# A change to a kernel

A Trainium2 kernel in raw Bass for eight cores. Each change is traced through the code before it is run; then its result is given, and at the end why.

## The inputs

The reference program's inputs, by name, type and shape, before any split over the cores:

~~~text
L0_attn_x: float32 [4, 1024, 128]
L0_attn_ln_w: float32 [128]
L0_attn_ln_b: float32 [128]
L0_attn_W_in: float32 [128, 512]
L0_attn_conv_w: float32 [256, 1, 4]
L0_attn_conv_b: float32 [256]
L0_attn_W_xproj: float32 [256, 136]
L0_attn_W_dt: float32 [8, 256]
L0_attn_b_dt: float32 [256]
L0_attn_A_log: float32 [256, 64]
L0_attn_D: float32 [256]
L0_attn_W_out: float32 [256, 128]
L0_ffn_wqkv: float32 [2, 128, 1536]
L0_ffn_q_scale: float32 [2, 64]
L0_ffn_k_scale: float32 [2, 64]
L0_ffn_wo: float32 [2, 512, 128]
L0_ffn_ln_g: float32 [2, 128]
L0_ffn_ln_b: float32 [2, 128]
L0_ffn_w1: float32 [2, 128, 682]
L0_ffn_b1: float32 [2, 682]
L0_ffn_w2: float32 [2, 341, 128]
L0_ffn_b2: float32 [2, 128]
L0_c: float32 [4, 128]
L0_wmod: float32 [128, 768]
~~~

## The kernel

This version passes the check below. Parts that the changes do not touch are left out, as marked.

~~~python
from contextlib import ExitStack
import numpy as np
import concourse.bass as bass
from concourse import mybir
F32 = mybir.dt.float32
BF16 = mybir.dt.bfloat16
ALU = mybir.AluOpType
ACT = mybir.ActivationFunctionType
AX = mybir.AxisListType.X
P = 128
BATCHES = 4
CORES = 8
PARTS = CORES // BATCHES
L = 1024
BANK = 512
NC2 = L // BANK
D = 128
HALVES = 2
DI = HALVES * P
NS = 64
TAPS = 4
RANK = D // 16
GRP = 32
NG = 2 * NS // GRP
LAYERS = 2
HEADS = 8
DH = 64
WIN = 64
# ... lines 29 to 32 left out
FROWS = [min(P, HID - P * f) for f in range(FB)]
OWN = 9 * WIN
REACH = LAYERS * (WIN + 2)
HALO = 4
LIVE = OWN + HALO
WARM = L - LIVE
OFF = L - OWN
LW = LIVE // NC2
KEPT = L - OWN
assert OWN - REACH + HALO >= KEPT and LIVE % NC2 == 0
AW = OWN + WIN
CW = AW // NC2
A0 = L - AW
# ... lines 46 to 51 left out
CCOLS = [(WIN - HALO, CW), (CW, AW)]
FCOLS = [(WIN, CW), (CW, AW)]
TILES = BANK // P
T_BLOCKS = 4
T_PAIRS = T_BLOCKS // 2
TURNED = T_BLOCKS * P
UPRIGHT = LIVE - TURNED
# ... lines 59 to 71 left out
SILU = "silu_and_others"
# ... lines 73 to 76 left out
class Steps:
    def __init__(self, eng, sem):
        self.eng, self.sem, self.k = eng, sem, 0
    def done(self, inst):
        inst.then_inc(self.sem, 1)
        self.k += 1
        return self.k
    def wait(self, k=None):
        self.eng.wait_ge(self.sem, self.k if k is None else k)
# ... lines 86 to 97 left out
WO_BANKS = (5, 4)
W2_BANKS = (3, 5)
# ... lines 100 to 103 left out
def adaln_block(nc, x, vecs, W_in, conv_w, W_xproj, W_dt, A_log, W_out, wqkv, wo, w1, w2, wmod,
# ... lines 105 to 107 left out
    with ExitStack() as ctx:
        def sb(name, shape, dt=F32):
            return ctx.enter_context(nc.sbuf_tensor(name, shape, dt))
        def sem(name):
            return ctx.enter_context(nc.semaphore(name))
        ps = ctx.enter_context(nc.psum_tensor("ps", [P, 8, BANK], F32))
        def banks(first, n=NC2, rows=slice(0, P)):
            return ps[rows, first:first + n, :].rearrange("p a b -> p (a b)")
        ident = sb("ident", [P, P])
        ident16 = sb("ident16", [P, P], BF16)
        centre = sb("centre", [P, P])
        mean_col = sb("mean_col", [P, 1])
        ln_var = sb("ln_var", [P, NC2, CWIN])
        rstd = sb("rstd", [P, NC2, CWIN])
        minus_half = sb("minus_half", [P, 1])
        xT = sb("xT", [P, L])
        hres = sb("hres", [P, L])
        hf = sb("hf", [P, AW])
        lnA = sb("lnA", [P, L])
# ... lines 127 to 132 stand in the diff
        vec_s = sb("vec_s", [P, sum(VECS.values())])
        at, col = {}, 0
        for name, width in VECS.items():
            at[name], col = vec_s[:, col:col + width], col + width
        qv = at["qk"].rearrange("p (l a) -> p l a", a=4)
        b1s = at["b1"].rearrange("p (l a f) -> p l a f", a=2, f=FB)
        epsv = sb("epsv", [P, 5])
        heads = sb("heads", [P, 2, GRP])
        unhead = sb("unhead", [P, P])
        mask = sb("mask", [P, 2, BANK], BF16)
        ARENA = 35700
        arena = sb("arena", [P, ARENA])
# ... lines 145 to 152 left out
        zs = carve3(HALVES, LIVE)
        zt = carve3(T_BLOCKS, DI)
        gated_t = carve3(T_BLOCKS, DI)
# ... lines 156 to 209 left out
        hs = carve(AW)
        fs = carve(AW)
        gbuf = carve3(FB, CW)
        abuf = carve3(FB, CW)
        qbd = carve(PAIRS * (NWIN + 1) * P).rearrange("p (a w n) -> p a w n", a=PAIRS, w=NWIN + 1)
        kT = carve3(PAIRS, AW)
        vtok = carve3(NWIN, INNER)
        oT = carve3(PAIRS, OWN)
        qcos = carve3(2, CW)
        qsin = carve3(2, CW)
        qsq = carve3(SQUARES, CW)
        ex, pT, pr = (carve3(2, BANK) for _ in range(3))
        nlog = carve(CW)
        ninv = carve(CW)
        nrest = carve(CW)
        nmax = carve3(2, PAIRS)
        qinv = carve3(NWIN + 1, PAIRS)
        ssum = carve3(2, PAIRS)
# ... lines 228 to 241 stand in the diff
        b_in = [sem(f"b_in{k}") for k in range(ROWS_B)]
        mod_loads = [(wmod_s, wmod), (ident[:], k_ident)]
        x_in = [s["x0_in"], s["x1_in"]]
        mamba_loads = [(w_in, W_in),
                       (convw, conv_w[0:P].rearrange("d o k -> o (d k)").broadcast_to([P, P * TAPS])),
                       (conv_cols, conv_w[P:DI].rearrange("d o k -> d (o k)")),
                       (A, A_log.rearrange("(m p) n -> p m n", p=P)),
# ... lines 249 to 261 left out
        def table(act, name):
            act.sem_inc(s["marks"], 1)
            act.preload_act_table_set(name)
        block = ctx.enter_context(nc.Block())
        @block.sync
        def _(sp):
            for ch in range(NC2):
                sp.dma_start(xT[:, ch * BANK:(ch + 1) * BANK], x[:, ch * BANK:(ch + 1) * BANK]).then_inc(x_in[ch], 16)
            for dst, src in mod_loads:
                sp.dma_start(dst, src).then_inc(s["mod_in"], 16)
            for dst, src in mamba_loads:
                sp.dma_start(dst, src).then_inc(s["mamba_in"], 16)
            for dst, src in layer_loads(0):
                sp.dma_start(dst, src).then_inc(weights_in[0], 16)
            sp.dma_start(heads[:], k_heads).then_inc(s["consts_in"], 16)
            def b_load(G):
                sp.dma_start(B_row[G % ROWS_B], b_rows[G:G + 1].broadcast_to([P, L])).then_inc(b_in[G % ROWS_B], 16)
            sp.wait_ge(s["bc_ok"], NC2)
            sp.dma_start(b_rows, bc[0:NS]).then_inc(s["b_out"], 16)
            sp.dma_start(c_rows, bc[NS:2 * NS, WARM:T0]).then_inc(s["c_out"], 16)
# ... lines 282 to 285 left out
            sp.dma_start(C_up, c_rows.unsqueeze(0).broadcast_to([P, NS, UPRIGHT])).then_inc(s["c_in"], 16)
            for G in range(2, ROWS_B):
                b_load(G)
            for G in range(ROWS_B, NS):
                sp.wait_ge(s["dbu_ok"], G - ROWS_B + 1)
                sp.wait_ge(s["dbp_ok"], HALVES * (G - ROWS_B + 1))
                b_load(G)
            sp.wait_ge(s["batch_ok"], NC2)
            for dst, src in layer_loads(1):
                sp.dma_start(dst, src).then_inc(weights_in[1], 16)
            for l in range(LAYERS):
                sp.wait_ge(s["v_ok"], ATILES * (l + 1) + 2)
                sp.dma_start(vtok[0:WIN, 1:NWIN:2, :], vtok[WIN:P, 0:NWIN - 1:2, :]).then_inc(s["v_moved"], 16)
                sp.dma_start(vtok[WIN:P, 1:NWIN:2, :], vtok[0:WIN, 2:NWIN:2, :]).then_inc(s["v_moved"], 16)
            for ch, (c0, c1) in enumerate(FCOLS):
                sp.wait_ge(s["end_ok"], ch + 1)
                sp.dma_start(out[:, c0 - WIN:c1 - WIN], xT[:, A0 + c0:A0 + c1]).then_inc(s["stored"], 16)
            sp.wait_ge(s["stored"], 16 * NC2)
        @block.tensor
        def _(pe):
# ... lines 306 to 315 left out
            def deviations(src, waits):
                for ch in range(NC2):
                    pe.wait_ge(*waits[ch])
                    x_ch = src(ch)
                    pe.matmul(ps[:, 4 + ch, 0:x_ch.shape[1]], centre[:], x_ch, start=True, stop=True)\
                        .then_inc(s["ln_dev"], 1)
            def ln_variances(q):
                for ch in range(NC2):
                    pe.wait_ge(s["ln_sq"], NC2 * q + ch + 1)
                    variances(6 + ch, lnB, ch * BANK, LN_WIDTHS[q]).then_inc(s["ln_var_ps"], 1)
            def ln_roots(q):
                for ch in range(NC2):
                    pe.wait_ge(s["ln_rstd"], NC2 * q + ch + 1)
                    on_all_rows(6 + ch, ch, LN_WIDTHS[q]).then_inc(s["ln_bc"], 1)
            def chunk(ap, ch, width=BANK, first=0):
                return ap[:, first + ch * width:first + (ch + 1) * width]
# ... lines 332 to 359 left out
            for ch in range(NC2):
                pe.wait_ge(s["xn_ok"], ch + 1)
                pe.matmul(ps[:, 2 + ch, :], w_in[:, P:DI], chunk(xn, ch, first=TAPS - 1), start=True, stop=True)\
                    .then_inc(s["xi_ps"], 1)
# ... lines 364 to 366 left out
            for ch in range(NC2):
# ... lines 368 to 370 left out
                mm.then_inc(s["xc_ps"], 1)
            pe.wait_ge(s["conv_ok"], 1)
            for m in range(HALVES):
                for k in (1, 0):
                    pe.wait_ge(s["u_ok"], HALVES - k)
# ... lines 376 to 384 left out
            pe.wait_ge(s["ln_kept"], NC2 * 2)
            for ch in range(NC2):
                bc_rows(ch)
            pe.wait_ge(s["ln_bc"], NC2 * 2)
            pe.wait_ge(s["xn_ok"], NC2)
# ... lines 390 to 393 left out
            mm.then_inc(s["z_ps"], 1)
# ... lines 395 to 398 left out
            mm.then_inc(s["z_ps"], 1)
# ... lines 400 to 404 left out
            mm.then_inc(s["ct_ps"], 1)
# ... lines 406 to 416 left out
            mm.then_inc(s["y_acc"], 1)
            def turn_pair(G, k):
                bank = ps[:, HT_BANK if G < NS - 1 or k == 0 else 6, :]
                pe.wait_ge(s["h_ok"], HALVES * (G + 1))
                if G or k:
                    if G < NS - 1 or k == 0:
                        pe.wait_ge(s["ht_ok"], T_PAIRS * G + k)
                for b in range(2):
                    for m in range(HALVES):
                        tokens = slice(UPRIGHT + (2 * k + b) * P, UPRIGHT + (2 * k + b + 1) * P)
                        mm = pe.transpose(bank[:, b * DI + m * P:b * DI + (m + 1) * P], hst[G % STATES][:, m, tokens],
                                          ident[:])
                mm.then_inc(s["ht_ps"], 1)
            def sum_pair(G, k):
                pe.wait_ge(s["ht_ok"], T_PAIRS * G + k + 1)
                pe.matmul(ps[:, k, :], ident[:], turned_C[(T_PAIRS * G + k) % TURNS], start=False, stop=False,
                          skip_group_check=True).then_inc(s["yt_acc"], 1)
            def sum_upright(G):
                pe.wait_ge(s["hc_ok"], G + 1)
                pe.wait_ge(s["dbu_ok"], min(G + 5, NS))
                pe.matmul(ps[:, UP_BANK, 0:HALVES * UPRIGHT], ident[:], up_C[G % 2].rearrange("p a n -> p (a n)"),
                          start=False, stop=False, skip_group_check=True).then_inc(s["y_up"], 1)
            for G in range(NS):
                turn_pair(G, 0)
                if G:
                    sum_pair(G - 1, 1)
                    sum_upright(G - 1)
                turn_pair(G, 1)
# ... lines 445 to 452 stand in the diff
                    for m in range(HALVES):
                        mm = pe.transpose(ps[:, 7 - 4 * k, m * DI + b * P:m * DI + (b + 1) * P],
                                          gated_t[:, 2 * k + b, m * P:(m + 1) * P], ident[:])
                mm.then_inc(s["back_ps"], 1)
            for ch in range(NC2):
                pe.wait_ge(s["gated"], ch + 1)
                if ch == 0:
# ... lines 460 to 466 stand in the diff
            ln_roots(2)
            def project(l, st):
                ch, j = st // BLOCKS, st % BLOCKS
                c0, c1 = CCOLS[ch]
# ... lines 471 to 476 stand in the diff
                          start=True, stop=True).then_inc(s["qk_ps"], 1)
            def values(l, t):
                n = ATILES * l + t
                pe.wait_ge(s["v_ok"], n + 1)
                pe.matmul(ps[:, 6 + n % 2, :], hs[:, t * P:(t + 1) * P], w_qkv[l][:, 2 * INNER:],
                          start=True, stop=True).then_inc(s["v_ps"], 1)
            def norms(l, st):
# ... lines 484 to 492 left out
            def query_norms(l, ch):
                pe.wait_ge(s["norm_min"], NC2 * l + ch + 1)
                c0 = CCOLS[ch][0]
                for w in range(max(ch * CWIN, 1), (ch + 1) * CWIN):
                    cols = slice(w * WIN - c0, (w + 1) * WIN - c0)
# ... lines 498 to 502 left out
            def inverse(l, f):
                ch, hp = f // PAIRS, f % PAIRS
                pe.wait_ge(s["norm_min"], NC2 * l + ch + 1)
                rows = slice(hp * GRP, (hp + 1) * GRP)
# ... lines 507 to 533 left out
            def weigh(l, w):
# ... lines 535 to 539 left out
                for hp in range(PAIRS):
                    for h in range(2):
                        head = slice(hp * P + h * DH, hp * P + (h + 1) * DH)
                        mm = pe.matmul(ps[h * DH:(h + 1) * DH, 4, hp * WIN:(hp + 1) * WIN], vtok[:, w, head],
                                       pT[:, n % 2, head], start=True, stop=True, skip_group_check=True)
                mm.then_inc(s["o_ps"], 1)
            def ffn(l, what, ch, f):
                K = NC2 * l + ch
                c0, c1 = FCOLS[ch]
                width = c1 - c0
                if what == "wo":
                    pe.wait_ge(s["o_ok"], NWIN * l + c1 // WIN)
                    if K and ch == 0:
                        pe.wait_ge(s["f_in"], K)
                    for hp in range(PAIRS):
                        mm = pe.matmul(ps[:, WO_BANKS[ch], 0:width], w_o[l][:, hp, :], oT[:, hp, c0 - WIN:c1 - WIN],
                                       start=(hp == 0), stop=(hp == PAIRS - 1))
                    mm.then_inc(s["wo_ps"], 1)
                if what == "dev":
# ... lines 559 to 564 stand in the diff
                    pe.wait_ge(s["f_kept"], K + 1)
                    variances(5, fsq, 0, width).then_inc(s["f_var"], 1)
                if what == "norm":
                    pe.wait_ge(s["f_rstd"], K + 1)
                    on_all_rows(5, ch, width).then_inc(s["f_bc"], 1)
                if what == "ag":
                    rows, o = FROWS[f], f * P
# ... lines 572 to 578 stand in the diff
                        pe.wait_ge(s["ff_ok"], FB * K + before)
                    pe.matmul(ps[0:rows, a_bank, 0:width], w_1[l][:, o:o + rows], fin[:, c0:c1], start=True, stop=True)
                    pe.matmul(ps[0:rows, g_bank, 0:width], w_1[l][:, HID + o:HID + o + rows], fin[:, c0:c1],
                              start=True, stop=True).then_inc(s["ag_ps"], 1)
                if what == "w2":
                    for k, rows in enumerate(FROWS):
                        pe.wait_ge(s["ff_ok"], FB * K + k + 1)
                        mm = pe.matmul(ps[:, W2_BANKS[ch], 0:width], w_2[l][0:rows, k, :], abuf[0:rows, k, 0:width],
                                       start=(k == 0), stop=(k == FB - 1))
                    mm.then_inc(s["w2_ps"], 1)
# ... lines 589 to 591 left out
            for l in range(LAYERS):
# ... lines 593 to 628 left out
        def _(act):
            own = Steps(act, s["act_step"])
            def ln_squares(q):
                width = LN_WIDTHS[q]
                for ch in range(NC2):
                    act.wait_ge(s["ln_dev"], NC2 * q + ch + 1)
                    act.activation(lnB[:, ch * BANK:ch * BANK + width], ps[:, 4 + ch, 0:width],
                                   ACT.Square).then_inc(s["ln_sq"], 1)
            def ln_eps(q):
                tiles = len(blocks_of(LN_WIDTHS[q]))
                for ch in range(NC2):
                    act.wait_ge(s["ln_var_ps"], NC2 * q + ch + 1)
                    act.activation(ln_var[:, ch, 0:tiles], ps[:, 6 + ch, 0:tiles], ACT.Identity, bias=epsv[:, 0:1]).then_inc(s["ln_eps"], 1)
# ... lines 642 to 644 left out
            act.activation(silu_c[:], at["c"], ACT.Silu).then_inc(s["silu_c"], 1)
# ... lines 646 to 650 left out
            act.copy(w_xT, ps[0:RANK, 0, 0:DI]).then_inc(s["wxt_ok"], 1)
            act.wait_ge(s["wstep_ps"], 1)
            act.copy(w_step.rearrange("p a n -> p (a n)"), ps[:, 1, 0:HALVES * DI]).then_inc(s["wstep_ok"], 1)
            for m, src, ready in ((1, u[:, 1, :], (s["conv_ok"], 1)), (0, banks(0), (s["xc_ps"], NC2))):
                act.wait_ge(*ready)
                act.activation(u[:, m, :], src, ACT.Silu, bias=at["conv_b"][:, m:m + 1]).then_inc(s["u_ok"], 1)
            act.wait_ge(s["mamba_in"], 16 * len(mamba_loads))
            table(act, EXP)
            own.done(act.activation(A, A, ACT.Exp))
            own.wait()
            act.mul(A, A, -1.0).then_inc(s["a_ok"], 1)
            for m in range(HALVES):
                act.wait_ge(s["dt_ps"], m + 1)
                act.activation(spY[:, m, :], banks(2 - 2 * m), ACT.Abs, bias=at["b_dt"][:, m:m + 1])\
                    .then_inc(s["sp_abs"], 1)
                act.wait_ge(s["sp_abs"], m + 1)
                act.activation(spY[:, m, :], spY[:, m, :], ACT.Exp, scale=-1.0).then_inc(s["sp_y"], 1)
                act.wait_ge(s["sp_y"], m + 1)
                act.activation(spT[:, m, :], spY[:, m, :], ACT.Identity, scale=-0.25, bias=epsv[:, 4:5])\
                    .then_inc(s["sp_t"], 1)
                act.activation(banks(2 - 2 * m), banks(2 - 2 * m), ACT.Relu, bias=at["b_dt"][:, m:m + 1])\
                    .then_inc(s["sp_relu"], 1)
            act.wait_ge(s["sp_y"], HALVES)
# ... lines 674 to 684 stand in the diff
                if G:
                    act.wait_ge(s["h_ok"], HALVES * (G - 1) + m + 1)
                act.activation(decay(m), steps[:, m, :], ACT.Exp, scale=A[:, m, G:G + 1]).then_inc(s["da_ok"], 1)
            def turned_outputs(G, k):
                n = T_PAIRS * G + k
                bank = ps[:, HT_BANK if G < NS - 1 or k == 0 else 6, :]
                act.wait_ge(s["ht_ps"], n + 1)
                if n >= TURNS:
                    act.wait_ge(s["yt_acc"], n - TURNS + 1)
# ... lines 694 to 696 left out
                o.then_inc(s["ht_ok"], 1)
            act.wait_ge(s["sp_ok"], HALVES)
            act.wait_ge(s["zs_ok"], 2)
            act.wait_ge(s["ct_ok"], 1)
            table(act, EXP)
            act.wait_ge(s["a_ok"], 1)
            for m in range(HALVES):
                act.wait_ge(s["tail_ok"], m + 1)
                decays(0, m)
            decays(1, 0)
            for G in range(1, NS):
                decays(G, 1)
                turned_outputs(G - 1, 0)
# ... lines 710 to 719 stand in the diff
            act.copy(zs[:, :, UPRIGHT:UPRIGHT + 2 * P], ps[:, 7, :].rearrange("p (a n) -> p a n", a=HALVES))\
                .then_inc(s["gated"], 1)
            ln_squares(2)
            ln_eps(2)
            def squares(l, st):
                n = STEPS * l + st
                act.wait_ge(s["qk_ps"], n + 1)
# ... lines 727 to 730 left out
            def value_copy(l, t):
                n = ATILES * l + t
                act.wait_ge(s["v_ps"], n + 1)
                act.copy(vtok[:, 2 * t, :], ps[:, 6 + n % 2, :]).then_inc(s["v_ok"], 1)
# ... lines 735 to 746 left out
            def exps(l, w):
# ... lines 748 to 750 left out
                for hp in range(PAIRS):
                    cols = slice(hp * P, (hp + 1) * P)
# ... lines 753 to 755 left out
            def turned(l, w):
# ... lines 757 to 759 left out
                act.copy(pT[:, n % 2, :], ps[:, 2 + n % 2, :]).then_inc(s["pt_ok"], 1)
            def ffn(l, what, ch, f):
                K = NC2 * l + ch
                width = FCOLS[ch][1] - FCOLS[ch][0]
                if what == "dev":
                    act.wait_ge(s["f_dev"], K + 1)
                    act.activation(fsq[:, 0:width], ps[:, 5, 0:width], ACT.Square).then_inc(s["f_sq"], 1)
                if what == "var":
                    act.wait_ge(s["f_var"], K + 1)
                    tiles = len(blocks_of(width))
                    act.activation(ln_var[:, ch, 0:tiles], ps[:, 5, 0:tiles], ACT.Identity, bias=epsv[:, 0:1]).then_inc(s["f_eps"], 1)
                if what == "ag":
                    rows = FROWS[f]
                    act.wait_ge(s["ag_ps"], FB * K + f + 1)
                    if f == 0 and K:
                        act.wait_ge(s["ff_ok"], FB * K)
                    act.activation(gbuf[0:rows, f, 0:width], ps[0:rows, row_banks(ch, f, l == LAYERS - 1)[1], 0:width],
                                   ACT.Gelu, bias=b1s[0:rows, l, 1, f:f + 1]).then_inc(s["g_ok"], 1)
# ... lines 778 to 821 left out
        def _(dve):
            own = Steps(dve, s["vec_step"])
            def ln_cols(q, ch):
                return slice(ch * BANK, ch * BANK + LN_WIDTHS[q])
            def ln_keep(q):
                width = LN_WIDTHS[q]
                for ch in range(NC2):
                    dve.wait_ge(s["ln_sq"], NC2 * q + ch + 1)
                    dve.tensor_copy(lnA[:, ln_cols(q, ch)], ps[:, 4 + ch, 0:width]).then_inc(s["ln_kept"], 1)
            def ln_end(q, dst, scale, shift, inc, off=0, chunks=range(NC2)):
                n = LN_WIDTHS[q]
                for ch in chunks:
                    cols = ln_cols(q, ch)
                    dve.wait_ge(s["ln_kept"], NC2 * q + ch + 1)
                    dve.wait_ge(s["ln_bc"], NC2 * q + ch + 1)
                    own.done(dve.tensor_tensor(lnA[:, cols], lnA[:, cols], ps[:, 6 + ch, 0:n], ALU.mult))
                    own.wait()
                    part = dst[:, ch * n:(ch + 1) * n]
                    if ch == 0 and off:
                        own.done(dve.tensor_scalar(part, lnA[:, cols], scale, shift, ALU.mult, ALU.add))
                        own.wait()
                        dve.tensor_scalar(part[:, 0:off], part[:, 0:off], at["flag"], None, ALU.mult).then_inc(s[inc], 1)
                    else:
                        dve.tensor_scalar(part, lnA[:, cols], scale, shift, ALU.mult, ALU.add).then_inc(s[inc], 1)
# ... lines 846 to 851 left out
            dve.memset(epsv[:, 4:5], 1.0 / 3.0)
            dve.memset(xn[:, 0:TAPS - 1], 0.0).then_inc(s["consts_ok"], 1)
            ln_keep(0)
            dve.wait_ge(s["mod_ps"], 1)
            dve.tensor_copy(mod[:], ps[:, 0, 0:6]).then_inc(s["mod_sb"], 1)
            dve.wait_ge(s["mod_sb"], 1)
            for j in range(2):
# ... lines 859 to 864 stand in the diff
                own.done(dve.tensor_scalar(gtmp[:, j, 0:1], g, -1.0, None, ALU.mult))
                own.wait()
                own.done(dve.tensor_tensor(gtmp[:, j, 0:1], gtmp[:, j, 0:1], g, ALU.max))
                own.done(dve.tensor_scalar(gtmp[:, j, 1:2], g, 0.0, 2.0, ALU.is_ge, ALU.mult))
# ... lines 869 to 877 stand in the diff
                dve.tensor_tensor(w_taps[:, k, :], w_in[:, 0:P], cw[:, k, :], ALU.mult)
            for m in range(HALVES):
                own.done(dve.tensor_scalar(diagD[:, m, :], ident[:], at["D"][:, m:m + 1], None, ALU.mult))
            own.wait()
            dve.sem_inc(s["prep_ok"], 1)
            dve.tensor_copy(ident16[:], ident[:]).then_inc(s["ident16_ok"], 1)
            ln_keep(1)
            ln_end(1, xn[:, TAPS - 1:], at["ln_w"], at["ln_b"], "xn_ok", off=OFF)
            conv, xi = u[:, 1, :], banks(2)
            dve.wait_ge(s["xi_ps"], NC2)
            own.done(dve.tensor_scalar(conv, xi, conv_cols[:, TAPS - 1:TAPS], None, ALU.mult))
            for k in range(1, TAPS):
                own.wait()
                last = dve.scalar_tensor_tensor(conv[:, k:], xi[:, 0:L - k], conv_cols[:, TAPS - 1 - k:TAPS - k],
                                                conv[:, k:], ALU.mult, ALU.add)
                if k < TAPS - 1:
                    own.done(last)
                else:
                    last.then_inc(s["conv_ok"], 1)
            def series(m):
# ... lines 898 to 900 left out
                own.wait()
                own.done(dve.scalar_tensor_tensor(t, t, -0.5, y, ALU.add, ALU.mult))
                own.wait()
                own.done(dve.scalar_tensor_tensor(t, t, 1.0, y, ALU.add, ALU.mult))
            def step_sizes(m):
# ... lines 906 to 908 left out
                own.wait()
# ... lines 910 to 913 left out
                own.wait()
                dve.sem_inc(s["up_free"], 1)
            def tails(m):
                last = WARM - 1
                dve.memset(steps[:, m, last:WARM], 0.0)
                dve.tensor_tensor_scan(steps[:, m, last - 1::-1], epsv[:, 1:2].broadcast_to([P, last]),
                                       delta_w[:, m, last:0:-1], 0.0, ALU.mult, ALU.add).then_inc(s["tail_ok"], 1)
            def step_inputs(m):
                for d, first, last in ((delta_w[:, m, :], 0, WARM), (steps[:, m, WARM:OFF], WARM, OFF)):
                    dve.scalar_tensor_tensor(du[:, m, first:last], d, at["flag"], u[:, m, first:last], ALU.mult, ALU.mult)
                dve.tensor_tensor(du[:, m, OFF:], steps[:, m, OFF:], u[:, m, OFF:], ALU.mult).then_inc(s["du_ok"], 1)
            series(0)
            for ch in range(NC2):
                dve.wait_ge(s["bc_ps"], ch + 1)
                dve.tensor_copy(bc[:, ch * BANK:(ch + 1) * BANK], ps[:, 4 + ch, :]).then_inc(s["bc_ok"], 1)
# ... lines 929 to 936 left out
            own.wait()
            def early(G):
                dve.wait_ge(b_in[G % ROWS_B], 16 * (G // ROWS_B + 1))
                if G == 2:
                    dve.wait_ge(s["y_acc"], 1)
                if G > 4:
                    dve.wait_ge(s["y_up"], G - 4)
                row = B_row[G % ROWS_B][:, 0:EARLY].unsqueeze(1).broadcast_to([P, HALVES, EARLY])
                dve.tensor_tensor(dBu[G % 3][:, :, 0:EARLY], du_ps, row, ALU.mult).then_inc(s["dbu_ok"], 1)
            def reduce(G, m):
                dve.wait_ge(s["dbu_ok"], G + 1)
                dve.wait_ge(s["dbp_ok"], HALVES * G + m + 1)
                dve.wait_ge(s["da_ok"], HALVES * G + m + 1)
                warm = dBu[G % 3][:, m, 0:WARM]
                return own.done(dve.scalar_tensor_tensor(warm, decay(m)[:, 0:WARM], 1.0, warm, ALU.mult, ALU.mult,
                                                         accum_out=start[:, G % 2, m:m + 1]))
            def scan(G, m, summed):
                own.wait(summed)
                if G >= STATES:
                    dve.wait_ge(s["ht_ps"], T_PAIRS * (G - STATES + 1))
                    dve.wait_ge(s["hc_ok"], G - STATES + 1)
                dve.tensor_tensor_scan(hst[G % STATES][:, m, :], decay(m)[:, WARM:], dBu[G % 3][:, m, WARM:],
                                       start[:, G % 2, m:m + 1], ALU.mult, ALU.add).then_inc(s["h_ok"], 1)
            for G in range(2):
                early(G)
            for G in range(NS):
                summed = reduce(G, 0)
                if G + 2 < NS:
                    early(G + 2)
                scan(G, 0, summed)
# ... lines 967 to 977 stand in the diff
            dve.wait_ge(s["back_ps"], 2)
            dve.wait_ge(s["gated"], 1)
            dve.tensor_copy(zs[:, :, UPRIGHT + 2 * P:], ps[:, 3, :].rearrange("p (a n) -> p a n", a=HALVES))\
                .then_inc(s["gated"], 1)
# ... lines 982 to 987 stand in the diff
            dve.sem_inc(s["halves_ok"], 2)
# ... lines 989 to 999 stand in the diff
                ch, j = st // BLOCKS, st % BLOCKS
                n = STEPS * l + st
                t = 2 * (j // PAIRS)
                c0, c1 = CCOLS[ch]
                if st == 0:
                    dve.wait_ge(weights_ok[l], N_SCALED)
# ... lines 1006 to 1009 left out
                dve.tensor_tensor(qcos[:, st % 2, 0:c1 - c0], ps[:, st % 2, 0:c1 - c0], tables[l][:, t, c0:c1], ALU.mult)
                dve.tensor_tensor(qsin[:, st % 2, 0:c1 - c0], ps[:, 2 + st % 2, 0:c1 - c0], tables[l][:, t + 1, c0:c1],
                                  ALU.mult).then_inc(s["halves_ok"], 1)
            def norm_piece(l, ch, k):
# ... lines 1014 to 1018 left out
                if k == 1:
                    own.wait()
                    own.done(dve.tensor_tensor(t, t, y, ALU.mult))
                if k == 2:
                    own.wait()
                    own.done(dve.scalar_tensor_tensor(y, t, -3.0, y, ALU.add, ALU.mult))
                if k == 3:
                    own.wait()
                    dve.tensor_scalar(y, y, -0.5, 1e12, ALU.mult, ALU.min).then_inc(s["norm_min"], 1)
            def second_head(l, st):
                ch, j = st // BLOCKS, st % BLOCKS
                q0, (c0, c1) = FCOLS[ch][0], CCOLS[ch]
                rows, win = slice(DH, P), "p (w i) -> p w i"
                dve.wait_ge(s["qbd_ok"], 1)
                dve.wait_ge(s["halves_ok"], STEPS * l + st + 3)
                dve.tensor_tensor(qbd[rows, j, q0 // WIN:c1 // WIN, WIN:],
                                  qcos[rows, st % 2, q0 - c0:c1 - c0].rearrange(win, i=WIN),
                                  qsin[rows, st % 2, q0 - c0:c1 - c0].rearrange(win, i=WIN), ALU.add).then_inc(s["q_ok"], 1)
# ... lines 1037 to 1041 left out
            def scaled(l, f):
                ch, hp = f // PAIRS, f % PAIRS
                c0, c1 = CCOLS[ch]
# ... lines 1045 to 1047 left out
                dve.tensor_tensor(kk, kk, ps[:, 6 + f % 2, 0:c1 - c0], ALU.mult).then_inc(s["k_ok"], 1)
            def row_max(l, w):
# ... lines 1050 to 1054 left out
                own.wait()
                dve.tensor_tensor(m, m, qinv[:, w + 1, :], ALU.mult).then_inc(s["max_ok"], 1)
            def row_sum(l, w):
                n = NWIN * l + w
                dve.wait_ge(s["exp_ok"], n + 3)
                dve.tensor_reduce(ssum[:, n % 2, :], ex[:, n % 2, :].rearrange("p (a j) -> p a j", j=P),
                                  AX, ALU.add).then_inc(s["sum_ok"], 1)
# ... lines 1062 to 1066 left out
            def head_out(l, w):
                dve.wait_ge(s["o_ps"], NWIN * l + w + 3)
                dve.tensor_copy(oT[:, :, w * WIN:(w + 1) * WIN],
                                ps[:, 4, 0:PAIRS * WIN].rearrange("p (a i) -> p a i", i=WIN)).then_inc(s["o_ok"], 1)
            def ffn(l, what, ch, f):
                K = NC2 * l + ch
                c0, c1 = FCOLS[ch]
# ... lines 1074 to 1084 stand in the diff
                if what == "norm":
                    dve.wait_ge(s["f_kept"], K + 1)
# ... lines 1087 to 1095 stand in the diff
                    dve.wait_ge(s["g_ok"], FB * K + f + 1)
                    if f == 0 and K:
                        dve.wait_ge(s["w2_ps"], K)
                    dve.scalar_tensor_tensor(abuf[0:rows, f, 0:width],
                                             ps[0:rows, row_banks(ch, f, l == LAYERS - 1)[0], 0:width],
                                             b1s[0:rows, l, 0, f:f + 1], gbuf[0:rows, f, 0:width], ALU.add, ALU.mult)\
# ... lines 1102 to 1119 stand in the diff
                        scaled(l, f)
                    if st < STEPS:
                        halves(l, st)
                    if 0 < (st - 1) % BLOCKS + 1 <= PAIRS and st:
                        second_head(l, st - 1)
                    for k in DVE_NORM_AT.get(st, ()):
                        norm_piece(l, 0, k)
# ... lines 1127 to 1156 left out
        def _(pool):
            def layer_norm(q):
                tiles = len(blocks_of(LN_WIDTHS[q]))
                for ch in range(NC2):
                    pool.wait_ge(s["ln_eps"], NC2 * q + ch + 1)
                    pool.tensor_tensor(rstd[:, ch, 0:tiles], ln_var[:, ch, 0:tiles],
                                       minus_half[:, 0:1].broadcast_to([P, tiles]), ALU.pow)\
                        .then_inc(s["ln_rstd"], 1)
            pool.memset(minus_half[:], -0.5).then_inc(s["pool_step"], 1)
            pool.wait_ge(s["pool_step"], 1)
# ... lines 1167 to 1170 left out
                layer_norm(q)
            pool.wait_ge(weights_in[0], 16 * N_LOADS)
            pool.wait_ge(s["xn_ok"], NC2)
            for a in range(2):
                pool.tensor_copy(head_halves(w_rot[0])[:, :, a, :], head_halves(w_qkv[0])[:, :, 1 - a, :])\
                    .then_inc(weights_ok[0], 1)
            for t in range(4):
# ... lines 1178 to 1183 stand in the diff
                    if G >= 3:
                        pool.wait_ge(s["h_ok"], HALVES * (G - 3) + m + 1)
                    pool.tensor_tensor(dBu[G % 3][:, m, EARLY:], du[:, m, EARLY:], B_row[G % ROWS_B][:, EARLY:], ALU.mult)\
                        .then_inc(s["dbp_ok"], 1)
            def upright_outputs(G):
                pool.wait_ge(s["h_ok"], HALVES * (G + 1))
                if G >= 2:
                    pool.wait_ge(s["y_up"], G - 1)
                row = C_up[:, G, :].unsqueeze(1).broadcast_to([P, HALVES, UPRIGHT])
                pool.tensor_tensor(up_C[G % 2], hst[G % STATES][:, :, 0:UPRIGHT], row, ALU.mult).then_inc(s["hc_ok"], 1)
# ... lines 1194 to 1196 left out
            pool.wait_ge(s["y_acc"], 1)
# ... lines 1198 to 1203 left out
            pool.wait_ge(s["hc_ok"], NS)
# ... lines 1205 to 1209 left out
            def raw(l, st):
                ch, j = st // BLOCKS, st % BLOCKS
                hp, n = j % PAIRS, STEPS * l + st
                c0, c1 = CCOLS[ch]
# ... lines 1214 to 1217 left out
                else:
                    q0, rows, win = FCOLS[ch][0], slice(0, DH), "p (w i) -> p w i"
# ... lines 1220 to 1224 left out
            def probs(l, w):
# ... lines 1226 to 1228 left out
                pool.tensor_tensor(pr[:, n % 2, :].rearrange("p (a j) -> p a j", j=P),
                                   ex[:, n % 2, :].rearrange("p (a j) -> p a j", j=P),
                                   srec[:, n % 2, :].unsqueeze(2).broadcast_to([P, PAIRS, P]),
                                   ALU.mult).then_inc(s["prob_ok"], 1)
            def ffn(l, what, ch, f):
                K = NC2 * l + ch
                width = FCOLS[ch][1] - FCOLS[ch][0]
                if what == "var":
                    tiles = len(blocks_of(width))
                    pool.wait_ge(s["f_eps"], K + 1)
                    pool.tensor_tensor(rstd[:, ch, 0:tiles], ln_var[:, ch, 0:tiles],
                                       minus_half[:, 0:1].broadcast_to([P, tiles]), ALU.pow)\
                        .then_inc(s["f_rstd"], 1)
# ... lines 1242 to 1269 left out
        for f, rows in enumerate(FROWS):
# ... lines 1271 to 1276 left out
def constants(part):
    ident = np.eye(P, dtype=np.float32)
# ... lines 1279 to 1287 left out
    own = np.where(j <= i, np.float32(0), no)
# ... lines 1289 to 1315 left out
    for core in range(CORES):
# ... lines 1317 to 1330 left out
    for core in range(CORES):
# ... lines 1332 to 1338 left out
~~~

## The check

Each version is built for the chip and then run in the instruction-level simulator with its race detector on. The run must end, and the outputs must be finite and agree with the reference within bounds. A version can fail by a data race, a semaphore race, a deadlock, NaN or inf, wrong values, a read of memory that it has not written, or a refusal by the build. The simulator fills memory that was never written with NaN and refuses most reads of bytes that still belong to an earlier tile.

## Change 1, to the kernel above

~~~diff
--- before.py
+++ after.py
@@ -127,6 +127,7 @@
         lnB = sb("lnB", [P, L])
         fin = sb("fin", [P, AW])
         mod = sb("mod", [P, 6])
+        early_mod = sb("early_mod", [P, 2])
         gate = sb("gate", [P, 2])
         gtmp = sb("gtmp", [P, 2, 2])
         silu_c = sb("silu_c", [P, 1])
@@ -228,14 +229,14 @@
         srec = carve3(2, PAIRS)
         fdev, fsq = lnB[:, 0:CW], lnB[:, BANK:BANK + CW]
         names = """consts_in centre_in x0_in x1_in vecs_in warm_up mod_in mamba_in attn_in silu_c mod_ps mod_sb consts_ok prep_ok a_ok
-            ln_dev ln_sq ln_var_ps ln_eps ln_rstd ln_bc ln_kept hres_ok xn_ok xi_ps conv_ok xc_ps z_ps u_ok zs_ok
+            ln_dev ln_sq ln_var_ps ln_eps ln_rstd ln_bc ln_kept hres_ok gate_ok xn_ok xi_ps conv_ok xc_ps z_ps u_ok zs_ok
             wxt_ps wxt_ok wstep_ps wstep_ok bc_ps bc_ok b_out c_out c_in dt_ps sp_abs sp_y sp_t sp_relu sp_ok du_ok up_free up_acc
-            ct_ps ct_ok dbu_ok dbp_ok tail_ok da_ok h_ok hc_ok y_acc ht_ps ht_ok yt_acc y_up silu_z gated gated_t back_ps gated_up
+            ct_ps ct_ok dbu_ok dbp_ok tail_ok da_ok h_ok hc_ok y_acc ht_ps ht_ok yt_acc y_up gated gated_t back_ps gated_up
             mix_ps x1_ok batch_ok
             ident16_ok qbd_ok w0_in w1_in w0_ok w1_ok hs_ok v_ps v_ok v_moved qk_ps sq_ok ss_ps halves_ok raw_ok
             norm_log norm_exp norm_min inv_ps qcol_ps q_ok k_ok
             sim_ps max_ok exp_ok sum_ok rsum_ok prob_ok pt_ps pt_ok o_ps o_ok wo_ps attn_ok fs_ok
-            f_dev f_sq f_kept f_var f_eps f_rstd f_bc f_norm f_in ag_ps g_ok ff_ok w2_ps f_out
+            f_dev f_sq f_kept f_var f_eps f_rstd f_bc f_norm f_in rest_sum rest_ok ag_ps g_ok ff_ok w2_ps f_out
             end_ok stored
             vec_step act_step pool_step marks""".split()
         s = {n: sem(n) for n in names}
@@ -445,8 +446,7 @@
                 sum_pair(G, 0)
             sum_pair(NS - 1, 1)
             sum_upright(NS - 1)
-            for ch in range(NC2):
-                pe.matmul(ps[:, 4 + ch, 0:LW], ident[:], chunk(hres, ch, LW, WARM), start=True, stop=False)
+            pe.wait_ge(s["h_ok"], HALVES * NS)
             for k in range(T_PAIRS):
                 pe.wait_ge(s["gated_t"], k + 1)
                 for b in range(2):
@@ -460,7 +460,7 @@
                     pe.wait_ge(s["gated_up"], 1)
                 for m in range(HALVES):
                     mm = pe.matmul(ps[:, 4 + ch, 0:LW], w_out[:, m, :], chunk(zs[:, m, :], ch, LW),
-                                   start=False, stop=(m == HALVES - 1))
+                                   start=(m == 0), stop=(m == HALVES - 1))
                 mm.then_inc(s["mix_ps"], 1)
             deviations(lambda ch: chunk(xT, ch, CW, A0), [(s["x1_ok"], ch + 1) for ch in range(NC2)])
             ln_variances(2)
@@ -471,6 +471,8 @@
                 col = (j // PAIRS) * INNER + (j % PAIRS) * P
                 if j == 0:
                     pe.wait_ge(s["hs_ok"], NC2 * l + ch + 1)
+                if j == 1 and l:
+                    pe.wait_ge(s["f_out"], NC2 * (l - 1) + ch + 2)
                 pe.wait_ge(s["halves_ok"], STEPS * l + st + 1)
                 pe.matmul(ps[:, st % 2, 0:c1 - c0], w_qkv[l][:, col:col + P], hs[:, c0:c1], start=True, stop=True)
                 pe.matmul(ps[:, 2 + st % 2, 0:c1 - c0], w_rot[l][:, col:col + P], hs[:, c0:c1],
@@ -559,6 +561,8 @@
                     pe.wait_ge(s["fs_ok"], K + 1)
                     if ch:
                         pe.wait_ge(s["f_in"], K)
+                    else:
+                        pe.wait_ge(s["attn_ok"], K + 1)
                     pe.matmul(ps[:, 5, 0:width], centre[:], fs[:, c0:c1], start=True, stop=True).then_inc(s["f_dev"], 1)
                 if what == "var":
                     pe.wait_ge(s["f_sq"], K + 1)
@@ -572,7 +576,10 @@
                     a_bank, g_bank = row_banks(ch, f, l == LAYERS - 1)
                     pe.wait_ge(s["f_in"], K + 1)
                     if f == 0 and K:
-                        pe.wait_ge(s["f_out"], K + 1)
+                        if K <= NC2 * (LAYERS - 1):
+                            pe.wait_ge(s["f_out"], K + 1)
+                        else:
+                            pe.wait_ge(s["end_ok"], K - NC2 * (LAYERS - 1))
                     apart = row_banks(ch, 1, l == LAYERS - 1) != row_banks(ch, 0, l == LAYERS - 1)
                     before = f - 1 if apart else f
                     if before > 0:
@@ -674,11 +681,12 @@
             table(act, LOG)
             for m in range(HALVES):
                 act.activation(spL[:, m, :], spY[:, m, :], ACT.Ln, bias=epsv[:, 1:2]).then_inc(s["sp_ok"], 1)
+            table(act, SILU)
             act.wait_ge(s["z_ps"], 1)
-            act.copy(zt.rearrange("p a n -> p (a n)"), banks(6)).then_inc(s["zs_ok"], 1)
+            act.activation(zt.rearrange("p a n -> p (a n)"), banks(6), ACT.Silu).then_inc(s["zs_ok"], 1)
             act.wait_ge(s["z_ps"], 2)
-            act.copy(zs[:, :, 0:UPRIGHT], ps[:, 4, 0:HALVES * UPRIGHT].rearrange("p (a n) -> p a n", a=HALVES))\
-                .then_inc(s["zs_ok"], 1)
+            act.activation(zs[:, :, 0:UPRIGHT], ps[:, 4, 0:HALVES * UPRIGHT].rearrange("p (a n) -> p a n", a=HALVES),
+                           ACT.Silu).then_inc(s["zs_ok"], 1)
             act.wait_ge(s["ct_ps"], 1)
             act.copy(C_cols.rearrange("p a n -> p (a n)"), ps[:, 5, 0:T_BLOCKS * NS]).then_inc(s["ct_ok"], 1)
             def decays(G, m):
@@ -710,10 +718,6 @@
                 if G + 1 < NS:
                     decays(G + 1, 0)
                 turned_outputs(G - 1, 1)
-            table(act, SILU)
-            act.activation(zt.rearrange("p a n -> p (a n)"), zt.rearrange("p a n -> p (a n)"), ACT.Silu)\
-                .then_inc(s["silu_z"], 1)
-            act.activation(zs[:, :, 0:UPRIGHT], zs[:, :, 0:UPRIGHT], ACT.Silu).then_inc(s["silu_z"], 1)
             for k in range(T_PAIRS):
                 turned_outputs(NS - 1, k)
             act.wait_ge(s["back_ps"], 1)
@@ -859,6 +863,8 @@
                 one = mod[:, 1 + 3 * j:2 + 3 * j]
                 own.done(dve.tensor_scalar(one, one, 1.0, None, ALU.add))
             own.wait()
+            for j in range(2):
+                dve.tensor_scalar(early_mod[:, j:j + 1], mod[:, 3 + j:4 + j], at["flag"], None, ALU.mult)
             ln_end(0, hres, mod[:, 1:2], mod[:, 0:1], "hres_ok")
             for j in range(2):
                 g = mod[:, 2 + 3 * j:3 + 3 * j]
@@ -869,9 +875,9 @@
                 own.wait()
                 own.done(dve.tensor_scalar(gtmp[:, j, 0:1], gtmp[:, j, 0:1], 0.25, None, ALU.max))
                 own.wait()
-                own.done(dve.scalar_tensor_tensor(gate[:, j:j + 1], gtmp[:, j, 1:2], -1.0, gtmp[:, j, 0:1],
-                                                  ALU.add, ALU.mult))
-            own.wait()
+                dve.scalar_tensor_tensor(gate[:, j:j + 1], gtmp[:, j, 1:2], -1.0, gtmp[:, j, 0:1],
+                                         ALU.add, ALU.mult).then_inc(s["gate_ok"], 1)
+            dve.wait_ge(s["gate_ok"], 2)
             dve.wait_ge(s["mamba_in"], 16 * len(mamba_loads))
             cw = convw.rearrange("p (d k) -> p k d", k=TAPS)
             for k in range(TAPS):
@@ -967,11 +973,11 @@
                 summed = reduce(G, 1)
                 scan(G, 1, summed)
             for k in range(T_PAIRS):
-                dve.wait_ge(s["silu_z"], 1)
+                dve.wait_ge(s["zs_ok"], 1)
                 dve.wait_ge(s["yt_acc"], T_PAIRS * (NS - 1) + k + 1)
                 dve.tensor_tensor(gated_t[:, pair_of(k), :].rearrange("p a n -> p (a n)"), ps[:, k, :],
                                   zt[:, pair_of(k), :].rearrange("p a n -> p (a n)"), ALU.mult).then_inc(s["gated_t"], 1)
-            dve.wait_ge(s["silu_z"], 2)
+            dve.wait_ge(s["zs_ok"], 2)
             dve.wait_ge(s["y_up"], NS)
             dve.tensor_tensor(zs[:, :, 0:UPRIGHT], ps[:, UP_BANK, 0:HALVES * UPRIGHT].rearrange("p (a n) -> p a n", a=HALVES),
                               zs[:, :, 0:UPRIGHT], ALU.mult).then_inc(s["gated_up"], 1)
@@ -982,6 +988,7 @@
             for ch in range(NC2):
                 cols = slice(WARM + ch * LW, WARM + (ch + 1) * LW)
                 dve.wait_ge(s["mix_ps"], ch + 1)
+                dve.wait_ge(s["pool_step"], 3)
                 dve.scalar_tensor_tensor(xT[:, cols], ps[:, 4 + ch, 0:LW], gate[:, 0:1], xT[:, cols],
                                          ALU.mult, ALU.add).then_inc(s["x1_ok"], 1)
             ln_keep(2)
@@ -989,11 +996,28 @@
             for name in ("k_ok", "f_out", "o_ok"):
                 dve.sem_inc(s[name], 1)
             dve.memset(hs[DH:P, 0:1], 0.0)
-            def shift(ch):
-                c0, c1 = ch * CW, (ch + 1) * CW
-                dve.tensor_copy(hs[0:DH, c0:c1], hf[0:DH, c0:c1])
-                c0 = max(c0, 1)
-                dve.tensor_copy(hs[DH:P, c0:c1], hf[DH:P, c0 - 1:c1 - 1]).then_inc(s["hs_ok"], 1)
+            dve.memset(fs[DH:P, 0:WIN + 1], 0.0)
+            def shifted(ch, make, dst, inc):
+                c0, c1 = ch
+                make(dst[0:DH, c0:c1], slice(0, DH), c0, c1)
+                last = min(c1, AW - 1)
+                make(dst[DH:P, c0 + 1:last + 1], slice(DH, P), c0, last).then_inc(s[inc], 1)
+            def block_norm(ch):
+                n, cols = CW, ln_cols(2, ch)
+                dve.wait_ge(s["ln_kept"], NC2 * 2 + ch + 1)
+                dve.wait_ge(s["ln_bc"], NC2 * 2 + ch + 1)
+                own.done(dve.tensor_tensor(lnA[:, cols], lnA[:, cols], ps[:, 6 + ch, 0:n], ALU.mult))
+                own.wait()
+                def scaled_norm(out, rows, a, b):
+                    at0 = ch * BANK - ch * CW
+                    if a < WIN:
+                        dve.tensor_scalar(out[:, 0:WIN - a], lnA[rows, at0 + a:at0 + WIN], early_mod[rows, 1:2],
+                                          early_mod[rows, 0:1], ALU.mult, ALU.add)
+                        out, a = out[:, WIN - a:], WIN
+                    return dve.tensor_scalar(out, lnA[rows, at0 + a:at0 + b], mod[rows, 4:5], mod[rows, 3:4],
+                                             ALU.mult, ALU.add)
+                shifted((ch * CW, (ch + 1) * CW), scaled_norm, hs, "hs_ok")
+                scaled_norm(hf[:, ch * CW:(ch + 1) * CW], slice(0, P), ch * CW, (ch + 1) * CW).then_inc(s["batch_ok"], 1)
             def second_heads(n):
                 return n // BLOCKS * PAIRS + min(n % BLOCKS, PAIRS) if n > 0 else 0
             def halves(l, st):
@@ -1074,11 +1098,11 @@
                 width = c1 - c0
                 if what == "wo":
                     dve.wait_ge(s["wo_ps"], K + 1)
-                    dve.tensor_tensor(hf[:, c0:c1], hf[:, c0:c1], ps[:, WO_BANKS[ch], 0:width], ALU.add).then_inc(s["attn_ok"], 1)
-                    dve.wait_ge(s["attn_ok"], K + 1)
-                    dve.tensor_copy(fs[0:DH, c0:c1], hf[0:DH, c0:c1])
-                    a, b = c0 + (ch > 0), min(c1 + 1, AW)
-                    dve.tensor_copy(fs[DH:P, a:b], hf[DH:P, a - 1:b - 1]).then_inc(s["fs_ok"], 1)
+                    def attended(out, rows, a, b):
+                        return dve.tensor_tensor(out, hf[rows, a:b], ps[rows, WO_BANKS[ch], a - c0:b - c0], ALU.add)
+                    shifted((c0, c1), attended, fs, "fs_ok")
+                    dve.wait_ge(s["fs_ok"], K + 1)
+                    attended(hf[:, c0:c1], slice(0, P), c0, c1).then_inc(s["attn_ok"], 1)
                 if what == "dev":
                     dve.wait_ge(s["f_sq"], K + 1)
                     dve.tensor_copy(fdev[:, 0:width], ps[:, 5, 0:width]).then_inc(s["f_kept"], 1)
@@ -1087,9 +1111,18 @@
                     dve.wait_ge(s["f_bc"], K + 1)
                     dve.tensor_tensor(fdev[:, 0:width], fdev[:, 0:width], ps[:, 5, 0:width], ALU.mult)\
                         .then_inc(s["f_norm"], 1)
+                    if l == LAYERS - 1:
+                        dve.wait_ge(s["attn_ok"], K + 1)
+                        rest = hf[:, c0:c1]
+                        dve.tensor_scalar(rest, rest, at["b2"][:, l:l + 1], gate[:, 1:2], ALU.add, ALU.mult)\
+                            .then_inc(s["rest_sum"], 1)
                     dve.wait_ge(s["f_norm"], K + 1)
                     dve.tensor_scalar(fin[:, c0:c1], fdev[:, 0:width], at["ln_g"][:, l:l + 1],
                                       at["ln_b2"][:, l:l + 1], ALU.mult, ALU.add).then_inc(s["f_in"], 1)
+                    if l == LAYERS - 1:
+                        dve.wait_ge(s["rest_sum"], ch + 1)
+                        own_cols = xT[:, A0 + c0:A0 + c1]
+                        dve.tensor_tensor(own_cols, own_cols, hf[:, c0:c1], ALU.add).then_inc(s["rest_ok"], 1)
                 if what == "ag":
                     rows = FROWS[f]
                     dve.wait_ge(s["ag_ps"], FB * K + f + 1)
@@ -1102,18 +1135,21 @@
                         .then_inc(s["ff_ok"], 1)
                 if what == "w2":
                     dve.wait_ge(s["w2_ps"], K + 1)
-                    dve.scalar_tensor_tensor(hf[:, c0:c1], ps[:, W2_BANKS[ch], 0:width], at["b2"][:, l:l + 1], hf[:, c0:c1],
-                                             ALU.add, ALU.add).then_inc(s["f_out"], 1)
-                    dve.wait_ge(s["f_out"], K + 2)
+                    dve.wait_ge(s["attn_ok"], K + 1)
                     if l < LAYERS - 1:
-                        shift(ch)
+                        def layer_out(out, rows, a, b):
+                            return dve.scalar_tensor_tensor(out, ps[rows, W2_BANKS[ch], a - c0:b - c0],
+                                                            at["b2"][rows, l:l + 1], hf[rows, a:b], ALU.add, ALU.add)
+                        shifted((c0, c1), layer_out, hs, "hs_ok")
+                        dve.wait_ge(s["hs_ok"], NC2 + K + 1)
+                        layer_out(hf[:, c0:c1], slice(0, P), c0, c1).then_inc(s["f_out"], 1)
                     else:
-                        dve.scalar_tensor_tensor(xT[:, A0 + c0:A0 + c1], hf[:, c0:c1], gate[:, 1:2],
+                        dve.wait_ge(s["rest_ok"], ch + 1)
+                        dve.scalar_tensor_tensor(xT[:, A0 + c0:A0 + c1], ps[:, W2_BANKS[ch], 0:width], gate[:, 1:2],
                                                  xT[:, A0 + c0:A0 + c1], ALU.mult, ALU.add).then_inc(s["end_ok"], 1)
             for ch in range(NC2):
-                ln_end(2, hf, mod[:, 4:5], mod[:, 3:4], "batch_ok", off=WIN, chunks=(ch,))
-                dve.wait_ge(s["batch_ok"], ch + 1)
-                shift(ch)
+                block_norm(ch)
+            dve.wait_ge(s["batch_ok"], NC2)
             for l in range(LAYERS):
                 for st in range(STEPS + 1):
                     for f in SCALED_AT.get(st, ()):
@@ -1178,6 +1214,12 @@
                 pool.tensor_tensor(tables[0][:, t, :], tables[0][:, t, :], qv[:, 0, t:t + 1].broadcast_to([P, AW]),
                                    ALU.mult).then_inc(weights_ok[0], 1)
             pool.wait_ge(weights_ok[0], N_SCALED)
+            pool.wait_ge(s["gate_ok"], 1)
+            pool.wait_ge(s["ln_dev"], NC2 * 2)
+            pool.tensor_tensor(hres[:, WARM:], hres[:, WARM:], gate[:, 0:1].broadcast_to([P, LIVE]), ALU.mult)\
+                .then_inc(s["pool_step"], 1)
+            pool.wait_ge(s["pool_step"], 2)
+            pool.tensor_tensor(xT[:, WARM:], xT[:, WARM:], hres[:, WARM:], ALU.add).then_inc(s["pool_step"], 1)
             def inject(G):
                 pool.wait_ge(b_in[G % ROWS_B], 16 * (G // ROWS_B + 1))
                 for m in range(HALVES):
~~~

### Trace

1. Hunks in order.
- New SBUF `early_mod` [P, 2].
- Semaphores: `gate_ok`, `rest_sum`, `rest_ok` in, `silu_z` out.
- PE: the two hres matmuls into banks 4 and 5 go, a wait on `h_ok` comes in, and the mix matmul gets `start=(m == 0)`.
- PE: `project` waits on `f_out` at `j == 1`; `dev` with ch 0 waits on `attn_ok`; `ag` with K=3 waits on `end_ok`.
- ACT: Silu is applied when zt and zs leave PSUM; the late Silu pair and its table load go.
- DVE: `early_mod` is written, gates signal `gate_ok`, gating waits on `zs_ok`, and x1 waits for `pool_step` 3.
- DVE: `shift` becomes `shifted`/`block_norm`; fs gets a memset; `wo`, `norm` and `w2` are rewritten over hf, hs, fs and xT.
- Pool: hres is scaled by the gate and added to xT.

2. `early_mod`. It is `mod[:, 3+j] * flag` for j=0,1, issued after `own.wait()`, which covers the "+1" on mod column 4. Column 0 is the masked shift and column 1 the masked scale. Its first reader is `block_norm`, thousands of DVE instructions later. Is a wait missing? The Trainium skill says a DVE read straight after a write can be stale. Here the `own.wait()` calls in `ln_end(0)` wait for later instructions of this strict FIFO queue, so the write has landed.

3. Gate. Both gate instructions drop `own.done`, so `own.k` does not count them, and later waits stay reachable. `dve.wait_ge(s["gate_ok"], 2)` replaces the `own.wait()`. Pool needs only gate column 0, and `gate_ok` 1 can only come from j=0.

4. ACT Silu. The order becomes LOG, Ln twice, `table(act, SILU)`, zt (`zs_ok` 1), zs (`zs_ok` 2), the C_cols copy, then the waits and `table(act, EXP)`. Does Exp run under the wrong set? `decays` comes after the EXP load. The late copy of zs is a plain copy, the turned outputs (lines left out) a plain copy or a scaled one, and `ln_squares(2)` uses Square; the Trainium skill says cheap functions sit in every set. Later loads lie in lines left out; code that formerly ran after SILU needed its own loads for Ln and Exp too.
DVE reads zt after `zs_ok` 1 and zs after `zs_ok` 2, and ACT's two increments come in order. Nothing in print waits on `silu_z` any more.

5. Pool sum. hres[:, 444:1024] *= gate, then xT[:, 444:1024] += hres. Who else reads hres? The PE deviations of q=1 raise `ln_dev` to 4, and Pool waits for `NC2 * 2` = 4. The removed PE matmul was the late reader in print. xT is read by the deviations of q=0, which also precede `ln_dev` 4 and had waited for the x DMAs. So Pool's writes follow both.
The second Pool instruction waits for `pool_step` 2; the memset gave 1, the first product gives 2, the sum gives 3. Lines 1167 to 1170 and 1205 to 1209 are left out, and no other printed line raises `pool_step`. DVE waits for 3 before x1. The value is x + g·h + g·mix, which equals the old g·(h+mix) + x.
Does Pool block a producer it needs? `gate_ok` and `ln_dev` 4 come from DVE and PE before any inject, so there is no cycle.

6. Mix matmul. For each ch, m=0 starts and m=1 stops in bank 4 or 5. Nothing accumulates from before, so the clear is right. The old start at this place was also `start=True`, with no printed access of those banks between. The `h_ok` wait for 128 was already met in `turn_pair(63, 0)`.

7. `block_norm`. ch 0: `at0` = 0, columns 0..64 use `early_mod` and 64..320 use mod. The upper half goes to hs[64:128, 1:321]; its `out[:, 0:64]` is columns 1..64. ch 1: `at0` = 192, so lnA 512..832; `last` = 639, so hs[64:128, 321:640] takes 319 columns from lnA 512..831. Widths match. Column 320 of the upper half now comes from ch 0, from source 319, which is right. Flag times (scale, shift) equals flag times the result. hs column 0 is the memset.
Each instruction takes lnA and its scalars from the same start partition, so no quadrants differ.

8. Column 64 of fs. The old code copied hf[64:128, 63] into it; now `dve.memset(fs[DH:P, 0:WIN + 1], 0.0)` stays there. Is the value wrong? With flag 0, hf column 63 is zero, so it agrees. With flag 1, layer 0 reaches back 66 columns and layer 1 another 66; `OWN - REACH + HALO` = 576 - 132 + 4 = 448 = KEPT, so only columns from 192 on must be right. An error at column 64 in layer 0's FFN is among columns whose attention already reaches before column 60. In layer 1's FFN the memset touches column 64 only. It is finite and discarded.
The memset falls after DVE saw `mix_ps` 2, so the printed mamba consumers in the arena are finished.

9. Layer 1's hs. `layer_out` writes hs columns 64.. in the lower half and 65.. in the upper, where the old shift rewrote from 0 or 1. hf columns 0..63 never change after `block_norm`, so the old hs values there, and upper column 64 from hf 63, remain right.

10. `wo`. Two reads of the wo bank write fs, then `fs_ok` K+1 is awaited, then hf is updated in place and `attn_ok` rises. With ch 0 that bank is 5, which `dev` overwrites; `pe.wait_ge(s["attn_ok"], K + 1)` closes it. With ch 1 it is bank 4 while `dev` writes bank 5, already guarded by `f_in` K. Could an `ag` matmul reach bank 4 before the third read ends? For ch 1's own `ag`, `f_in` K+1 follows on the DVE queue. For ch 0's, `row_banks` and the schedule are left out, so this stays open.

11. `w2`, layer 0. `hs_ok`: 2 after `block_norm`, 3 for K=0, 4 for K=1; the waits `NC2 + K + 1` are 3 and 4. Only then is hf overwritten. `hs_ok` 3 now comes before the third read of bank 3. Does `project` overwrite bank 3? For l=1, st=0 it writes banks 0 and 2; st=1 writes 1 and 3, after `f_out` ≥ 0+0+2 = 2, which is one seed plus K=0. For ch 1, j=1 waits for 3, covering bank 5 before layer 1's wo. `values` uses 6 and 7. The banks of `norms` are left out.
Does layer 1's `attended` read hf before it landed? `wo_ps` follows PE's waits on `f_out` 2 and 3, so it does not.

12. Last layer. `rest` = (hf + b2)·gate after `attn_ok`; xT += rest after `rest_sum` ch+1; then xT += w2·gate after `rest_ok` ch+1. The sum equals the old one. Scaling hf of ch 0 cannot harm ch 1, since `shifted` reads only its own chunk's columns. `f_out` stops at 3: K=1 waits for 2, K=2 for 3, and K=3 turns to `end_ok` 1, given by K=2. No printed wait asks for `f_out` 4.

13. Weighing. The order, counts and arithmetic close everywhere in print. The riskiest access is the third read of a wo or w2 bank after `fs_ok` or `hs_ok` has been given; `attn_ok` in `dev` and `f_out` at `j == 1` close it for banks 5 and 3. What remains are unseen bank choices (`row_banks`, `norms`) and possible hidden uses of `pool_step`. If one of these fails, it would be as a data race. The forecast is a pass.

Verdict before the run: it passes the check (chance of passing: 80 in 100).

### Result

The version passed the check. It also gave the right result on a Trainium2 chip.

## Why change 1 passed

A near version failed with a data race:

~~~text
RaceCondition: Single-core race (core 0)
WRITE(hf) without proper synchronization with prior op READ(hf) which is DVE instruction #508, but this WRITE is only synchronized with DVE instructions through #506.
Prior Instruction I-5274 : DVE TensorTensor wait:S[wo_ps]>=1 out=[dt.float32@arena_set+7402:[[35700, 64], [1, 256]]] in=[dt.float32@hf_set+64:[[640, 64], [1, 256]], dt.float32@ps_set+2560:[[4096, 64], [1, 256]]] op=AluOpType.add 
Current Instruction I-5276 : DVE TensorTensor out=[dt.float32@hf_set+64:[[640, 128], [1, 256]]] in=[dt.float32@hf_set+64:[[640, 128], [1, 256]], dt.float32@ps_set+2560:[[4096, 128], [1, 256]]] op=AluOpType.add  update:S[attn_ok]++1
~~~

From that version to this one:

~~~diff
--- before.py
+++ after.py
@@ -472,4 +472,6 @@
                 if j == 0:
                     pe.wait_ge(s["hs_ok"], NC2 * l + ch + 1)
+                if j == 1 and l:
+                    pe.wait_ge(s["f_out"], NC2 * (l - 1) + ch + 2)
                 pe.wait_ge(s["halves_ok"], STEPS * l + st + 1)
                 pe.matmul(ps[:, st % 2, 0:c1 - c0], w_qkv[l][:, col:col + P], hs[:, c0:c1], start=True, stop=True)
@@ -560,4 +562,6 @@
                     if ch:
                         pe.wait_ge(s["f_in"], K)
+                    else:
+                        pe.wait_ge(s["attn_ok"], K + 1)
                     pe.matmul(ps[:, 5, 0:width], centre[:], fs[:, c0:c1], start=True, stop=True).then_inc(s["f_dev"], 1)
                 if what == "var":
@@ -573,5 +577,8 @@
                     pe.wait_ge(s["f_in"], K + 1)
                     if f == 0 and K:
-                        pe.wait_ge(s["f_out"], K + 1)
+                        if K <= NC2 * (LAYERS - 1):
+                            pe.wait_ge(s["f_out"], K + 1)
+                        else:
+                            pe.wait_ge(s["end_ok"], K - NC2 * (LAYERS - 1))
                     apart = row_banks(ch, 1, l == LAYERS - 1) != row_banks(ch, 0, l == LAYERS - 1)
                     before = f - 1 if apart else f
@@ -1095,4 +1102,5 @@
                         return dve.tensor_tensor(out, hf[rows, a:b], ps[rows, WO_BANKS[ch], a - c0:b - c0], ALU.add)
                     shifted((c0, c1), attended, fs, "fs_ok")
+                    dve.wait_ge(s["fs_ok"], K + 1)
                     attended(hf[:, c0:c1], slice(0, P), c0, c1).then_inc(s["attn_ok"], 1)
                 if what == "dev":
@@ -1134,4 +1142,5 @@
                                                             at["b2"][rows, l:l + 1], hf[rows, a:b], ALU.add, ALU.add)
                         shifted((c0, c1), layer_out, hs, "hs_ok")
+                        dve.wait_ge(s["hs_ok"], NC2 + K + 1)
                         layer_out(hf[:, c0:c1], slice(0, P), c0, c1).then_inc(s["f_out"], 1)
                     else:
~~~

The place where the near version broke is the in-place update of `hf` in `wo`. `shifted((c0, c1), attended, fs, "fs_ok")` issues two adds that read `hf`, one for rows 0 to 63 and one for rows 64 to 127; only the second signals `fs_ok`. Then `attended(hf[:, c0:c1], slice(0, P), c0, c1)` overwrites all 128 rows. `dve.wait_ge(s["fs_ok"], K + 1)` makes that write wait for both reads.

The near version lacks this line. Its message names a DVE write of `hf` on 128 rows at offset 64, 256 columns, against an earlier read of 64 rows with the same offset and width, which takes PSUM and waits on `wo_ps` 1: the first of the `attended` pair of K=0. The write was ordered only through #506, the read is #508. So the rule, from the message, is that for the race detector DVE queue order alone does not order a later write after an earlier read.

`dve.wait_ge(s["hs_ok"], NC2 + K + 1)` does the same for `layer_out` and `hf` in layer 0. The run stopped at the first pair, so what the other added waits prevent (`attn_ok` before bank 5 is rewritten, `f_out` before bank 3 is, `end_ok` in place of an `f_out` count that stops at 3) is not run.

The trace in hindsight. The forecast was right. Steps 10 and 11 decided it: they put the in-place `hf` update after `fs_ok` and `hs_ok`, and close banks 5 and 3 with `attn_ok` and `f_out`. Step 12 rightly counts `f_out` to 3 and gives K=3 `end_ok` 1.

Step 13 ranks the third bank read as riskiest; the near version's message points first to the `hf` overwrite, which step 10 passes in half a sentence without naming the hazard. One aside is false: step 2 puts `block_norm` thousands of DVE instructions after the `early_mod` writes, but the message numbers the still later `wo` read as DVE instruction #508, so it is hundreds. The step's argument rests on the `own.wait()` calls and stands.

Steps 5, 10 and 11 left doubts on hidden lines (`pool_step`, `row_banks`, `norms`); the pass settles them for the simulator. Step 4's claim on later table loads rested on left-out lines, and so did its "plain copy" in `turned_outputs`, whose lines 694 to 696 are not printed.

To carry over. When a DVE update in place is moved behind other DVE instructions that read the old value, check that a semaphore wait on the last of those reads precedes the write; then recount every semaphore whose increment moved.
